# A change to a kernel

A Trainium2 kernel in raw Bass. Each change is traced through the code before it is run; then its result is given, and at the end why.

## The inputs

From the reference program:

~~~python
kernel_name = 'mk_decoder_preln_d1_seqx_r2_9893c3'
~~~

The reference program's inputs, by name, type and shape:

~~~text
x: float32 [8, 512, 512]
ctx_1024: float32 [8, 512, 512]
L0_attn_queries: float32 [4, 128, 512]
L0_attn_combiners: float32 [4, 512, 128]
L0_xattn_Wq: float32 [512, 512]
L0_xattn_bq: float32 [512]
L0_xattn_Wk: float32 [512, 512]
L0_xattn_bk: float32 [512]
L0_xattn_Wv: float32 [512, 512]
L0_xattn_bv: float32 [512]
L0_ffn_router_w: float32 [512, 16]
L0_ffn_router_b: float32 [16]
L0_ffn_w_gate: float32 [16, 512, 704]
L0_ffn_w_up: float32 [16, 512, 704]
L0_ffn_w_down: float32 [16, 704, 512]
L0_ffn_sw_gate: float32 [512, 704]
L0_ffn_sw_up: float32 [512, 704]
L0_ffn_sw_down: float32 [704, 512]
~~~

## The kernel

This version passes the check below. Parts that the changes do not touch are left out, as marked.

~~~python
from contextlib import ExitStack
import concourse.bass as bass
from concourse import mybir
F32 = mybir.dt.float32
F32R = mybir.dt.float32r
BF16 = mybir.dt.bfloat16
I32 = mybir.dt.int32
U32 = mybir.dt.uint32
U16 = mybir.dt.uint16
ALU = mybir.AluOpType
ACT = mybir.ActivationFunctionType
AX_X = mybir.AxisListType.X
P = 128
B, S, D = 8, 512, 512
NT = S // P
NC = D // P
H = NC
N = B * S
E, K, F = 16, 2, 704
CAP = -(-5 * N * K // (4 * E))
ET = CAP // P
NSLOT = E * ET
FC = -(-F // P)
FH = F - (FC - 1) * P
GU = 2 * (FC - 1) + 1
WC = GU + FC
PAD = CAP
EPS = 1e-5
SCALE = float(D) ** -0.5
BANKS = 8
ROWS = 98
XS = 3
def three_pass(pe, out, parts):
    last = None
    todo = []
    for lh, ll, rh, rl in parts:
        todo += [(lh, rh), (lh, rl), (ll, rh)]
    for i, (left, right) in enumerate(todo):
        last = pe.matmul(out, left, right, start=(i == 0), stop=(i == len(todo) - 1))
    return last
def build(nc, a):
    Y = nc.dram_tensor("tokens_normed", (N + PAD, 2 * D), U16, kind="Internal").ap()
    slots = nc.dram_tensor("slots", (E * CAP, 2), F32, kind="Internal").ap()
    with ExitStack() as ctx:
        def sb(name, shape, dt):
            return ctx.enter_context(nc.sbuf_tensor(name, shape, dt))
        base, _ = nc.bump_sbuf(ROWS * D * 4)
        placed = []
        def at(row, shape, dt=F32):
            placed.append(row)
            return nc.alloc_sbuf_tensor_at(f"buffer{len(placed)}", [P] + shape, dt, offset=base + int(row * D * 4))
        shared = {
# ... lines 53 to 55 left out
            "ps": [ctx.enter_context(nc.psum_tensor(f"ps{i}", [P, 512], F32)) for i in range(BANKS)],
# ... lines 57 to 59 left out
def phase1(nc, ctx, a, Y, shared, at):
    out = a["out"]
    ident, slot_list, slots = shared["ident"], shared["slot_list"], shared["slots"]
    ps = shared["ps"]
    def sb(name, shape, dt):
        return ctx.enter_context(nc.sbuf_tensor(name, shape, dt))
    def sem(name):
        return ctx.enter_context(nc.semaphore(name))
    BANK = {"Y1T": (0, 1, 2, 3), "V": (4, 5, 6, 7), "Q": (4, 5, 6, 7), "G": (1,), "YT": (2, 3, 4, 5),
            "T": (6, 7, 0, 1), "SC": (2, 3, 4, 5), "M": (7,), "PT": (0, 1, 2, 3), "A": (5, 6, 7, 0), "PV": (1, 2, 3, 4),
            "W": (5, 6, 7, 0), "KR": (4,), "QB": (2,), "LP": (6,), "LX": (7,), "X": (7,)}
    def bank_of(step, b, i=0):
        return ps[BANK[step][i]]
    s_mm = {k: ctx.enter_context(nc.semaphore(f"s_mm_{k}")) for k in BANK}
    s_ev = {k: ctx.enter_context(nc.semaphore(f"s_ev_{k}")) for k in BANK}
    def filled(eng, step, b, i=0):
        eng.wait_ge(s_mm[step], len(BANK[step]) * b + i + 1)
    def drained(eng, step, b, i=0):
        if 0 <= b < B:
            eng.wait_ge(s_ev[step], len(BANK[step]) * b + i + 1)
    WH, WL = at(22, [NC, D], F32R), at(26, [NC, D], F32R)
    VWH, VWL = at(30, [NC, D], F32R), at(34, [NC, D], F32R)
    QT = at(0, [H, H, P])
    CT = at(4, [H, H * P])
    key_row, bv_all = at(50, [D]), at(51, [D])
    rw = sb("rw", [P, NC, E], F32)
    rwp = sb("rwp", [P, NC, 2 * E], F32R)
    logits_T = sb("logits_T", [2 * E, S], F32)
    rb_all = sb("rb_all", [P, E], F32)
    bias_col = sb("bias_col", [P, 2 * NC], F32)
    qbias = sb("qbias", [P, 2 * NC + 1], F32)
    before = sb("before", [P, P], BF16)
# ... lines 92 to 100 left out
    G = at(12, [H * P])
    M = at(13, [H * P])
# ... lines 103 to 109 left out
    vh, vl = at(76, [NT, D], F32R), at(80, [NT, D], F32R)
# ... lines 111 to 113 left out
    def halves(b, t):
        return halves_last[t] if b == B - 1 else halves_rows[t % 2]
    def token_rows(first, odd, even, shape, dt=F32):
        parts = [at(row, shape, dt) for row in (first, odd, even)]
        return lambda b: parts[0 if b == 0 else 1 if b % 2 else 2]
# ... lines 119 to 122 left out
    def turned(b, t):
        return turned_rows[t] if b else turned_first[t]
    def token_halves(b, t):
        return tw(b)[:, :, t * P:(t + 1) * P].bitcast(U16).rearrange("p c (n two) -> p c n two", two=2)
# ... lines 127 to 145 left out
    s_w, s_small = sem("s_w"), sem("s_small")
# ... lines 147 to 153 left out
    s_vh = sem("s_vh")
# ... lines 155 to 167 left out
    s_cnt = sem("s_cnt")
    def sync(sp):
        def load_x(b):
            if b >= XS:
                sp.wait_ge(s_out, 16 * (b - XS + 1))
            sp.dma_start(x[b % XS][:], a["x"][b].rearrange("(t p) d -> p t d", p=P)).then_inc(s_x[b % XS], 16)
        for dst, src in ((bias_col[:, 0:NC], a["bq"].rearrange("(c p) -> p c", p=P)),
                         (bias_col[:, NC:2 * NC], a["bk"].rearrange("(c p) -> p c", p=P)),
                         (bv_all[:], a["bv"].partition_broadcast(P)),
                         (rb_all[:], a["rb"].partition_broadcast(P)),
                         (rw[:], a["rw"].rearrange("(c p) e -> p c e", p=P))):
            with nc.allow_non_contiguous_dma(reason="a few columns of biases"):
                sp.dma_start(dst, src).then_inc(s_small, 16)
        for j in range(NC):
            rows = slice(j * P, (j + 1) * P)
            sp.dma_start(wq_raw[:, j, :], a["WqT"][rows, :]).then_inc(s_wqk[j], 16)
            sp.dma_start(wk_raw[:, j, :], a["WkT"][rows, :]).then_inc(s_wqk[j], 16)
            if j == NC - 2:
                load_x(0)
        sp.dma_start(wv_raw[:], a["Wv"].rearrange("(c p) n -> p c n", p=P)).then_inc(s_wv, 16)
        sp.dma_start(CT[:], a["CT"]).then_inc(s_w, 16)
        sp.dma_start(QT[:], a["QT"]).then_inc(s_w, 16)
        def step(name, b):
            if name == "C":
                if b >= 1:
                    sp.wait_ge(s_cl, NC * b)
                sp.dma_start(craw[:], a["ctxT"][b].rearrange("(c p) k -> p c k", p=P)).then_inc(s_c, 16)
                if b == 0:
                    for first in range(1, XS):
                        load_x(first)
            if name == "TURN":
                if b == 0:
                    sp.wait_ge(s_out, 16 * (B - 1))
                    for stored in s_yout:
                        sp.wait_ge(stored, 16 * NT * (B - 1) // 2)
                for t in range(NT):
                    sp.dma_start_transpose(turned(b, t)[:], Y[b * S + t * P:b * S + (t + 1) * P, :])\
                        .then_inc(s_turn, 16)
            if name == "PV":
                rows = slice(b * S, (b + 1) * S)
                sp.wait_ge(s_base, NT * (b + 1))
                sp.wait_ge(s_out, 16 * b)
                sp.dma_start(out[rows, :].rearrange("(t p) d -> p t d", p=P), x[b % XS][:]).then_inc(s_out, 16)
                for t in range(NT):
                    sp.wait_ge(s_halves, NT * b + t + 1)
                    sp.dma_start(Y[b * S + t * P:b * S + (t + 1) * P, :],
                                 halves(b, t)[:].rearrange("p two d -> p (two d)")).then_inc(s_yout[t % 2], 16)
                if b + XS < B:
                    load_x(b + XS)
        return step
    def gpsimd(pool):
        n_pool = [0]
        def link(ins):
            n_pool[0] += 1
            ins.then_inc(s_pool, 1)
            pool.wait_ge(s_pool, n_pool[0])
# ... lines 224 to 235 left out
        for k in range(K):
            pool.iota(pairs[:, :, k, :, 0].bitcast(I32), [[S, B], [P, NT]], 0, 1).then_inc(s_const, 1)
        pool.memset(vh[:, 0, :].bitcast(F32), 0.0).then_inc(s_zero, 1)
        pool.wait_ge(s_zero, 1)
        for dst, dt in ((Y, U16), (out, F32)):
# ... lines 241 to 249 left out
        def step(name, b):
            if name == "C":
                if b >= 1:
                    filled(pool, "SC", b - 1, NT - 1)
                for c in range(NC):
                    pool.wait_ge(s_ch, NC * b + c + 1)
                    pool.tensor_tensor(cl[:, c, :], craw[:, c, :], ch[:, c, :].bitcast(F32),
                                       ALU.subtract).then_inc(s_cl, 1)
            if name == "PV":
                if b < B - 2:
                    pool.wait_ge(s_stat[0], b + 3)
                else:
                    drained(pool, "V", b + 1, NT - 1)
                for t in range(NT):
                    pool.wait_ge(s_y2, NT * b + t + 1)
                    pool.tensor_tensor(x[b % XS][:, t, :], x[b % XS][:, t, :], y2[:, t, :],
                                       ALU.add).then_inc(s_base, 1)
                if b == B - 1:
                    pool.wait_ge(s_ttop, NT)
                    pool.wait_ge(s_tlow, NT)
                for t in range(NT):
                    n = NT * b + t
                    if n >= 2:
                        pool.wait_ge(s_yout[t % 2], 16 * (n // 2))
                    words = y2[:, t, :].bitcast(U16).rearrange("p (d two) -> p d two", two=2)
                    for half in range(2):
                        last = pool.tensor_copy(halves(b, t)[:, half, :], words[:, :, 1 - half])
                    last.then_inc(s_halves, 1)
            if name == "LN1":
                for t in range(NT):
                    pool.wait_ge(s_y1, NT * b + t + 1)
                    pool.tensor_tensor(x[b % XS][:, t, :], x[b % XS][:, t, :], bv_all[:], ALU.add)\
                        .then_inc(s_xb, 1)
            if name == "SCATTER":
                pool.wait_ge(s_pair, 2 * (b + 1))
                if b == 0:
                    pool.wait_ge(s_fill, 16)
                for k in range(K):
                    for t in range(NT):
                        pool.indirect_dma_start(slots[:, :], bass.IndirectOffsetOnAxis(ap=slot_u[:, b, k, t:t + 1], axis=0),
                                                pairs[:, b, k, t, :], None, bounds_check=E * CAP - 1,
                                                oob_is_err=False).then_inc(s_scat, 16)
        return step
    def scalar(act):
        def copy(dst, src):
            return act.activation(dst, src, ACT.Copy)
        def normalise(k, dst, b, done):
            act.wait_ge(s_stat[k], b + 1)
            for t in range(NT):
                act.activation(dst[:, t, :], x[b % XS][:, t, :], ACT.Identity, bias=shift[k][:, t:t + 1],
                               scale=rstd[k][:, t:t + 1]).then_inc(done, 1)
        def normalise_x2(b):
            if b >= 1:
                act.wait_ge(s_halves, NT * b)
                act.wait_ge(s_base, NT * b)
            normalise(2, y2, b, s_y2)
        def step(name, b):
# ... lines 307 to 365 left out
            if name == "G":
                filled(act, "G", b)
                bank = bank_of("G", b, 0)
                copy(G[:], bank[:]).then_inc(s_ev["G"], 1)
                for c in range(NC):
                    filled(act, "YT", b, c)
                    bank = bank_of("YT", b, c)
                    copy(yT[:, c, :], bank[:]).then_inc(s_ev["YT"], 1)
            if name == "SC":
                for t in range(NT):
# ... lines 376 to 378 left out
                    act.activation(prob[:, t, :], bank[:], ACT.Exp, bias=nbias[:, t:t + 1],
                                         scale=SCALE, accum_out=rsum[:, t:t + 1]).then_inc(s_ev["SC"], 1)
            if name == "PT":
                for c in range(NT):
                    filled(act, "PT", b, c)
                    bank = bank_of("PT", b, c)
                    copy(ph[:, c, :], bank[:]).then_inc(s_ph, 1)
            if name == "C":
                act.wait_ge(s_c, 16 * (b + 1))
                if b >= 1:
                    filled(act, "SC", b - 1, NT - 1)
                for c in range(NC):
                    copy(ch[:, c, :], craw[:, c, :]).then_inc(s_ch, 1)
            if name == "V":
                for t in range(NT):
                    filled(act, "V", b, t)
                    bank = bank_of("V", b, t)
                    copy(vh[:, t, :], bank[:]).then_inc(s_vh, 1)
                    if t == 1 and b >= 1:
                        normalise_x2(b - 1)
        return step
    def vector(dve):
        n_dve = [0]
        def link(ins):
            n_dve[0] += 1
            ins.then_inc(s_dve, 1)
            dve.wait_ge(s_dve, n_dve[0])
        def inverse_deviation(k):
            link(dve.tensor_tensor(veps[:], mv[:, :, 1], eps_col[:].to_broadcast([P, NT]), ALU.add))
            link(dve.scalar_tensor_tensor(rstd[k][:].bitcast(I32), veps[:].bitcast(I32), 1, flip[:],
                                          ALU.logical_shift_right, ALU.bitwise_xor))
            link(dve.tensor_tensor(rstd[k][:].bitcast(I32), rstd[k][:].bitcast(I32), magic[:], ALU.add))
            for _ in range(3):
                link(dve.tensor_tensor(rt[:], rstd[k][:], rstd[k][:], ALU.mult))
                link(dve.scalar_tensor_tensor(rt[:], rt[:], -0.5, veps[:], ALU.mult, ALU.mult))
                link(dve.scalar_tensor_tensor(rstd[k][:], rt[:], 1.5, rstd[k][:], ALU.add, ALU.mult))
        def statistics(b, t):
            return dve.bn_stats(stats[:, t, :], x[b % XS][:, t, :])
        def deviations(k, b, used, counted=False):
            if not counted:
                for t in range(NT):
                    last = statistics(b, t)
                link(last)
            for t in range(NT):
                last = dve.bn_aggr(mv[:, t, :], stats[:, t, :])
            link(last)
            dve.wait_ge(used, NT * b)
            inverse_deviation(k)
            dve.scalar_tensor_tensor(shift[k][:], mv[:, :, 0], -1.0, rstd[k][:], ALU.mult, ALU.mult)\
                .then_inc(s_stat[k], 1)
        def key_row_ready(b):
            dve.wait_ge(s_y1, NT * (b + 1))
            if b >= 1:
                filled(dve, "PT", b - 1, NT - 1)
        def key_row_and_statistics(b, t):
            last = dve.tensor_tensor_reduce(krow_products[:, t, :], y[:, t, :], key_row[:], 1.0, 0.0,
                                            ALU.mult, ALU.add, krow[:, t:t + 1])
            if b + 1 < B:
                if t == 0:
                    dve.wait_ge(s_x[(b + 1) % XS], 16 * ((b + 1) // XS + 1))
                last = statistics(b + 1, t)
            if t == NT - 1:
                link(last)
        def key_row_bias():
            dve.tensor_tensor(krow[:], krow[:], qbias[:, 2 * NC:2 * NC + 1].to_broadcast([P, NT]), ALU.add)\
                .then_inc(s_krow, 1)
# ... lines 445 to 449 left out
        def step(name, b):
# ... lines 451 to 460 left out
            if name == "WV":
# ... lines 462 to 465 left out
                dve.wait_ge(s_rw, 1)
                dve.tensor_tensor(rwp[:, :, E:2 * E], rw[:], rwp[:, :, 0:E].bitcast(F32), ALU.subtract).then_inc(s_rw, 1)
            if name == "TOK":
                dve.wait_ge(s_turn, 16 * NT * (b + 1))
                for t in range(NT):
                    dve.tensor_copy(token_halves(b, t)[:, :, :, 0], turned(b, t)[:, NC:2 * NC, :]).then_inc(s_tlow, 1)
                for t in range(NT):
                    cols = slice(t * P, (t + 1) * P)
                    dve.wait_ge(s_th, NT * b + t + 1)
                    dve.tensor_tensor(tl(b)[:, :, cols], tw(b)[:, :, cols], th(b)[:, :, cols].bitcast(F32),
                                      ALU.subtract).then_inc(s_tl, 1)
            if name == "QB":
                filled(dve, "QB", 0)
                bank = bank_of("QB", b, 0)
                dve.tensor_copy(qbias[:], bank[:, 0:2 * NC + 1]).then_inc(s_ev["QB"], 1)
                drained(dve, "QB", 0)
            if name == "ST0":
# ... lines 483 to 490 left out
            if name == "A":
                for t in range(NT):
                    filled(dve, "A", b, t)
                    bank = bank_of("A", b, t)
                    dve.tensor_tensor(x[b % XS][:, t, :], bank[:], x[b % XS][:, t, :], ALU.add).then_inc(s_ev["A"], 1)
            if name == "LN1":
                drained(dve, "A", b, NT - 1)
                deviations(1, b, s_y1)
            if name == "V":
                if b >= 1:
                    key_row_ready(b)
                for t in range(NT):
                    if b >= 1:
                        key_row_and_statistics(b, t)
                    dve.wait_ge(s_vh, NT * b + t + 1)
                    bank = bank_of("V", b, t)
                    dve.tensor_tensor(vl[:, t, :], bank[:], vh[:, t, :].bitcast(F32), ALU.subtract)\
                        .then_inc(s_ev["V"], 1)
                if b >= 1:
                    key_row_bias()
            if name == "Y1T":
                for c in range(NC):
                    dve.wait_ge(s_y1h, NC * b + c + 1)
                    filled(dve, "Y1T", b, c)
                    bank = bank_of("Y1T", b, c)
                    dve.tensor_tensor(y1l[:, c, :], bank[:], y1h[:, c, :].bitcast(F32), ALU.subtract)\
                        .then_inc(s_ev["Y1T"], 1)
            if name == "Q":
                for c in range(NC):
# ... lines 520 to 522 left out
                    dve.scalar_tensor_tensor(ql[:, c, :], bank[:], qbias[:, 2 * c:2 * c + 1],
                                               qh[:, c, :].bitcast(F32), ALU.add, ALU.subtract)\
                        .then_inc(s_ev["Q"], 1)
            if name == "SC":
                dve.wait_ge(s_krow, b + 1)
                for t in range(NT):
# ... lines 529 to 532 left out
                    dve.tensor_scalar(nbias[:, t:t + 1], mr[:, t:t + 1], krow[:, t:t + 1], -SCALE,
                                      ALU.subtract, ALU.mult).then_inc(s_nb, 1)
            if name == "PT":
                for c in range(NT):
# ... lines 537 to 539 left out
                    dve.tensor_tensor(pl[:, c, :], bank[:], ph[:, c, :].bitcast(F32), ALU.subtract)\
                        .then_inc(s_ev["PT"], 1)
            if name == "PV":
                drained(dve, "SC", b, NT - 1)
# ... lines 544 to 605 left out
    def tensor(pe):
        def f32_group(out, pairs):
            for i, (left, right) in enumerate(pairs):
                last = pe.matmul(out, left, right, start=(i == 0), stop=(i == len(pairs) - 1))
            return last
        def transposes(step, b, src, c):
            for t in range(NT):
                last = pe.transpose(bank_of(step, b, c)[:, t * P:(t + 1) * P], src[:, t, c * P:(c + 1) * P],
                                    ident[:])
            last.then_inc(s_mm[step], 1)
        pe.wait_ge(s_const, 8)
        def step(name, b):
            if name == "INIT":
# ... lines 619 to 625 left out
                pe.wait_ge(s_bkb, 1)
                pe.wait_ge(s_small, 16 * 5)
                f32_group(bank_of("KR", b)[:], [(M[:, j * P:(j + 1) * P], wq_raw[:, j, :])
                                                for j in range(NC)]).then_inc(s_mm["KR"], 1)
# ... lines 630 to 637 left out
            if name == "V":
                if b == 0:
                    pe.wait_ge(s_wh, NC + 1)
                pe.wait_ge(s_cl, NC * (b + 1))
                drained(pe, "PV", b - 1, 3)
                drained(pe, "A", b, 2)
                for t in range(NT):
                    cols = slice(t * P, (t + 1) * P)
                    parts = [(ch[:, c, cols], cl[:, c, cols], VWH[:, c, :], VWL[:, c, :]) for c in range(NC)]
                    three_pass(pe, bank_of("V", b, t)[:], parts).then_inc(s_mm["V"], 1)
            if name == "Y1T":
                pe.wait_ge(s_y1, NT * (b + 1))
                if b == 0:
# ... lines 651 to 654 left out
                    transposes("Y1T", b, y, c)
            if name == "Q":
                drained(pe, "Y1T", b, NC - 1)
                if b == 0:
                    drained(pe, "W", 0, NC - 1)
                for c in range(NC):
                    drained(pe, "V", b, c)
                    cols = slice(c * P, (c + 1) * P)
                    parts = [(WH[:, j, cols], WL[:, j, cols], y1h[:, j, :], y1l[:, j, :]) for j in range(NC)]
                    three_pass(pe, bank_of("Q", b, c)[:], parts).then_inc(s_mm["Q"], 1)
            if name == "LP":
                pe.wait_ge(s_tl, NT * (b + 1))
                drained(pe, "LP", b - 1)
# ... lines 668 to 696 left out
                              start=True, stop=True).then_inc(s_mm["T"], 1)
            if name == "SC":
                drained(pe, "Q", b, NC - 1)
                drained(pe, "YT", b + 1, 3)
                for t in range(NT):
                    cols = slice(t * P, (t + 1) * P)
                    three_pass(pe, bank_of("SC", b, t)[:], [(qh[:, c, cols], ql[:, c, cols], ch[:, c, :], cl[:, c, :])
                                                            for c in range(NC)]).then_inc(s_mm["SC"], 1)
            if name == "X":
                pe.wait_ge(s_pick, b + 1)
                drained(pe, "LX", b)
                pe.wait_ge(s_cnt, b)
                for t in range(NT):
# ... lines 710 to 731 left out
                        cols = slice(h * P, (h + 1) * P)
                        last = pe.matmul(bank_of("A", b, t)[:, cols], yT[:, h, t * P:(t + 1) * P], M[:, cols],
                                         start=True, stop=True)
                    last.then_inc(s_mm["A"], 1)
            if name == "PV":
                drained(pe, "PT", b, NT - 1)
                for t in range(NT):
                    cols = slice(t * P, (t + 1) * P)
                    three_pass(pe, bank_of("PV", b, t)[:], [(ph[:, c, cols], pl[:, c, cols], vh[:, c, :], vl[:, c, :])
                                                            for c in range(NT)]).then_inc(s_mm["PV"], 1)
        return step
    return {"sync": sync, "gpsimd": gpsimd, "scalar": scalar, "vector": vector, "tensor": tensor,
            "filled": filled, "drained": drained, "s_cl": s_cl, "s_krow": s_krow, "s_xb": s_xb, "s_base": s_base,
            "s_yout": s_yout, "s_out": s_out, "s_scat": s_scat, "s_turn": s_turn, "s_ttop": s_ttop, "s_tlow": s_tlow,
            "s_tl": s_tl, "th": th, "tl": tl}
def phase2(nc, ctx, a, Y, shared, at, attn):
    out = a["out"]
    slot_list, slots = shared["slot_list"], shared["slots"]
    filled, drained = attn["filled"], attn["drained"]
    RING = 22
    RAW = 6
    TMP = 3
    TURN_AT = RAW + 4
    def sem(name):
        return ctx.enter_context(nc.semaphore(name))
    ps = shared["ps"]
    gate_bank = [ps[0], ps[2]]
    up_bank = [ps[1], ps[3]]
# ... lines 760 to 764 left out
    xp = [at(62 + t, [2 * NC, P], U16) for t in range(ET)]
    xh, xl, xw = at(52, [NC, CAP], F32R), at(84, [NC, CAP], F32R), at(84, [NC, CAP])
    hh, hl = at(68, [FC, CAP], F32R), at(75.5, [FC - 1, CAP], F32R)
    silu = [at(row, [512]) for row in (50, 67, 83)]
    ht = [at(row, [512]) for row in (96, 97, 51)]
    ost = at(89, [ET, D])
    s_raw = [sem(f"t_raw{i}") for i in range(RAW)]
    s_wh, s_wl = sem("t_wh"), sem("t_wl")
    s_xg, s_xp, s_xtop, s_xlow = sem("t_xg"), sem("t_xp"), sem("t_xtop"), sem("t_xlow")
    s_xh, s_xl = sem("t_xh"), sem("t_xl")
    s_gu, s_silu, s_ht, s_hh, s_hl = sem("t_gu"), sem("t_silu"), sem("t_ht"), sem("t_hh"), sem("t_hl")
    s_down, s_ost = sem("t_down"), sem("t_ost")
    s_list = sem("t_list")
    s_add = [sem(f"t_add{i}") for i in range(ET)]
    groups = [(0, g, NT, g == B - 1) for g in range(B)] + [(1 + e, e, ET, True) for e in range(E)]
    NG = len(groups)
    tiles_of = [tiles for _, _, tiles, _ in groups]
    tiles_before = [sum(tiles_of[:g]) for g in range(NG + 1)]
    gathered = [sum(tiles for job, _, tiles, _ in groups[:g] if job > 0) for g in range(NG + 1)]
    def cuts(g):
        n = tiles_of[g] * P
        return [(0, n)] if n <= 512 else [(0, n // 2), (n // 2, n // 2)]
    units = [(g, c, j) for g in range(NG) for c in range(FC) for j in range(len(cuts(g)))]
    unit_no = {u: n for n, u in enumerate(units)}
    n_chunks = (1 + E) * WC
    FIRST = RING - RAW
    ahead = {"V": [("WEIGHTS", (0, 2))], "Q": [("WEIGHTS", (2, 6)), ("TURN", 0)], "SC": [("WEIGHTS", (6, 8))],
             "PT": [("TOK", 0), ("WEIGHTS", (8, FIRST))]}
    order = []
    for i in range(-1, B):
        steps = [("Y1T", i), ("V", i), ("ST0", i + 1), ("LN0", i + 1), ("INIT", i + 1), ("Q", i), ("G", i + 1),
                 ("T", i + 1), ("WV", i + 1), ("QB", i + 1), ("SC", i), ("M", i + 1), ("PT", i),
                 ("C", i + 1), ("A", i + 1), ("LN1", i + 1), ("PV", i), ("LN2", i)]
        if i == -1:
            steps.remove(("C", 0))
            steps.insert(steps.index(("WV", 0)), ("C", 0))
            steps.append(("V", 0))
        if i == 0:
            steps.remove(("V", 0))
        for name, b in steps:
# ... lines 805 to 820 left out
    def ring_slot_free(eng, n):
        if n < 4:
            filled(eng, "A", B - 1, NT - 1)
        elif n < 6:
            eng.wait_ge(attn["s_cl"], NC * B)
        elif n < 8:
            eng.wait_ge(attn["s_out"], 16 * (B - 2))
        elif n < 16:
            filled(eng, "Q", B - 1, NC - 1)
        else:
            for stored in attn["s_yout"]:
                eng.wait_ge(stored, 16 * NT * B // 2)
            if n >= 17:
                eng.wait_ge(s_gu, unit_no[(0, FC - 1, 0)] + 1)
    def split_after(g, step):
        job, _, _, last = groups[g]
        if g == 0 and step == 3:
            return list(range(FIRST, WC))
        if g == 1 and step == 3:
            return list(range(WC, RING))
        if not last:
            return []
        done = range(GU, WC) if step == "down" else range(2 * step, min(2 * step + 2, GU))
        return [job * WC + i + RING for i in done if job * WC + i + RING < n_chunks]
    def wait_last_use(eng, n):
        job, i = divmod(n, WC)
        g = B - 1 + job
        if i < GU:
            eng.wait_ge(s_gu, unit_no[(g, i // 2, len(cuts(g)) - 1)] + 1)
        else:
            eng.wait_ge(s_down, tiles_before[g + 1])
    def adds_of(g, t):
        return sum(tiles > t for tiles in tiles_of[:g])
    def rows_of(c):
        return P if c < FC - 1 else FH
    def tail(g):
        after = tiles_of[g + 1] if g + 1 < NG and groups[g + 1][0] > 0 else 0
        for t in range(max(tiles_of[g], after)):
            if t < after:
                yield "x", g + 1, t
            if t < tiles_of[g]:
                yield "down", g, t
    def halves_of(t):
        return xw[:, :, t * P:(t + 1) * P].bitcast(U16).rearrange("p c (n two) -> p c n two", two=2)
    def expert_tokens_free(eng, g):
        eng.wait_ge(s_gu, unit_no[(g - 1, FC - 1, len(cuts(g - 1)) - 1)] + 1)
    def sync(sp):
        step = attn["sync"](sp)
        def turn_tokens(g):
            sp.wait_ge(s_xg, 16 * gathered[g + 1])
            if gathered[g]:
                sp.wait_ge(s_xtop, gathered[g])
                sp.wait_ge(s_xlow, gathered[g])
            for t in range(ET):
                sp.dma_start_transpose(xp[t][:], xn[:, t, :]).then_inc(s_xp, 16)
        def load_tokens(g):
            sp.wait_ge(attn["s_ttop"], NT * g)
            sp.wait_ge(attn["s_tlow"], NT * g)
            if g >= 2:
                sp.wait_ge(s_gu, unit_no[(g - 2, FC - 1, 0)] + 1)
            step("TURN", g)
        def load_weights(n):
            if n >= RAW:
                sp.wait_ge(s_wl, n - RAW + 1)
            elif n == 0:
                filled(sp, "M", B - 1)
            job, i = divmod(n, WC)
            sp.dma_start(wraw[n % RAW][:], a["wts"][job, :, i * D:(i + 1) * D]).then_inc(s_raw[n % RAW], 16)
# ... lines 889 to 896 left out
                step(name, b)
        for stored in attn["s_yout"]:
            sp.wait_ge(stored, 16 * NT * B // 2)
        sp.wait_ge(attn["s_out"], 16 * B)
        for g in range(1, B):
            load_tokens(g)
            if g == 3:
                for n in range(RING, RING + RAW):
                    load_weights(n)
        sp.wait_ge(attn["s_scat"], 16 * K * NT * B)
        sp.dma_start(slot_list[:].rearrange("p (e t) k -> p e (t k)", e=E),
                     slots.rearrange("(e p t) k -> p e (t k)", e=E, t=ET)).then_inc(s_list, 16)
        for n in range(RING, n_chunks):
# ... lines 910 to 915 left out
    def gpsimd(pool):
        step = attn["gpsimd"](pool)
        def split(n):
            pool.wait_ge(s_wh, n + 1)
            pool.tensor_tensor(wl[n % RING][:], wraw[n % RAW][:], wh[n % RING][:].bitcast(F32),
                               ALU.subtract).then_inc(s_wl, 1)
        def rows_at(e, t):
            return bass.IndirectOffsetOnAxis(ap=slot_list[:, e * ET + t, 0:1].bitcast(U32), axis=0)
        def gather(g):
            if g == B:
                pool.wait_ge(s_gu, unit_no[(B - 2, FC - 1, 0)] + 1)
            else:
                pool.wait_ge(s_xp, 16 * gathered[g])
            for t in range(ET):
                pool.indirect_dma_start(xn[:, t, :], None, Y[:, :], rows_at(groups[g][1], t),
                                        bounds_check=N + PAD - 1).then_inc(s_xg, 16)
# ... lines 932 to 937 left out
        for g, (job, part, tiles, last) in enumerate(groups):
            if g >= B and g + 1 < NG:
                gather(g + 1)
            for c in range(FC):
                for n in split_after(g, c):
                    split(n)
                if (g, c) in scatter_after:
                    step("SCATTER", scatter_after[g, c])
                if (g, c) == (B - 1, 1):
                    for stored in attn["s_yout"]:
                        pool.wait_ge(stored, 16 * NT * B // 2)
                    pool.wait_ge(s_list, 16)
                    gather(B)
            for t in range(tiles):
                pool.wait_ge(s_ost, tiles_before[g] + t + 1)
# ... lines 953 to 966 left out
    def scalar(act):
        step = attn["scalar"](act)
        def copy(dst, src):
            return act.activation(dst, src, ACT.Copy)
        def split(n):
            act.wait_ge(s_raw[n % RAW], 16 * (n // RAW + 1))
            if n >= RING:
                wait_last_use(act, n - RING)
            else:
                ring_slot_free(act, n)
            copy(wh[n % RING][:], wraw[n % RAW][:]).then_inc(s_wh, 1)
        def x_top(g, t):
            copy(halves_of(t)[:, :, :, 1], xp[t][:, 0:NC, :]).then_inc(s_xtop, 1)
        def x_hi(g, t):
            cols = slice(t * P, (t + 1) * P)
            n = gathered[g] + t
            act.wait_ge(s_xtop, n + 1)
            act.wait_ge(s_xlow, n + 1)
            copy(xh[:, :, cols], xw[:, :, cols]).then_inc(s_xh, 1)
        def h_hi(u):
            g, c, j = units[u]
            first, n = cuts(g)[j]
            act.wait_ge(s_ht, u + 1)
            copy(hh[0:rows_of(c), c, first:first + n], ht[u % TMP][0:rows_of(c), 0:n]).then_inc(s_hh, 1)
        for name, b in order:
            if name == "WEIGHTS":
                for n in range(*b):
                    split(n)
            elif name not in ("RAW",):
                step(name, b)
        act.wait_ge(attn["s_xb"], NT * B)
        for g in range(NG):
            for c in range(FC):
                for j, (first, n) in enumerate(cuts(g)):
                    u = unit_no[(g, c, j)]
                    if u >= TMP:
                        act.wait_ge(s_ht, u - TMP + 1)
                    act.wait_ge(s_gu, u + 1)
                    bank = gate_bank[u % 2] if c < FC - 1 else up_bank[u % 2]
# ... lines 1006 to 1028 left out
    def vector(dve):
        step = attn["vector"](dve)
        def x_low(g, t):
            dve.tensor_copy(halves_of(t)[:, :, :, 0], xp[t][:, NC:2 * NC, :]).then_inc(s_xlow, 1)
        def x_lo(g, t):
            n = gathered[g] + t
            dve.wait_ge(s_xh, n + 1)
            cols = slice(t * P, (t + 1) * P)
            dve.tensor_tensor(xl[:, :, cols], xw[:, :, cols], xh[:, :, cols].bitcast(F32), ALU.subtract)\
                .then_inc(s_xl, 1)
        def h_lo(u):
            g, c, j = units[u]
            first, n = cuts(g)[j]
            rows = rows_of(c)
            lo = hl[:, c] if c < FC - 1 else hh[FH:P, c]
            dve.wait_ge(s_hh, u + 1)
            dve.tensor_tensor(lo[:, first:first + n], ht[u % TMP][0:rows, 0:n],
                              hh[0:rows, c, first:first + n].bitcast(F32), ALU.subtract).then_inc(s_hl, 1)
        for name, b in order:
            if name not in ("RAW", "WEIGHTS"):
                step(name, b)
        for g, (job, part, _, _) in enumerate(groups):
            for c in range(FC):
                for j, (first, n) in enumerate(cuts(g)):
                    u = unit_no[(g, c, j)]
                    if u >= TMP:
                        dve.wait_ge(s_hl, u - TMP + 1)
                    dve.wait_ge(s_silu, u + 1)
                    rows = slice(0, P) if c < FC - 1 else slice(FH, 2 * FH)
                    dve.tensor_tensor(ht[u % TMP][0:rows_of(c), 0:n], up_bank[u % 2][rows, 0:n],
                                      silu[u % TMP][0:rows_of(c), 0:n], ALU.mult).then_inc(s_ht, 1)
                    if u > unit_no[(g, 0, 0)]:
                        h_lo(u - 1)
                    for name, b in router.get((g, c), []):
                        step(name, b)
            h_lo(u)
            for what, gx, t in tail(g):
                if what == "x":
                    if t == 0:
                        dve.wait_ge(s_xp, 16 * gathered[gx + 1])
                        expert_tokens_free(dve, gx)
                        x_low(gx, t)
                    if t + 1 < ET:
                        x_low(gx, t + 1)
                    x_lo(gx, t)
                    continue
                n = tiles_before[g] + t
                dve.wait_ge(s_down, n + 1)
                if n == 0:
                    dve.wait_ge(attn["s_out"], 16 * B)
                if adds_of(g, t):
                    dve.wait_ge(s_add[t], 16 * adds_of(g, t))
                if job == 0:
                    dve.tensor_copy(ost[:, t, :], down_bank[n % 2][:]).then_inc(s_ost, 1)
                else:
                    if n == tiles_before[B]:
                        dve.wait_ge(s_list, 16)
                    gate = slot_list[:, part * ET + t, 1:2]
                    dve.tensor_scalar(ost[:, t, :], down_bank[n % 2][:], gate, None, ALU.mult).then_inc(s_ost, 1)
    def tensor(pe):
        step = attn["tensor"](pe)
# ... lines 1090 to 1144 left out
def kernel(x, ctx_1024, L0_attn_queries, L0_attn_combiners, L0_xattn_Wq, L0_xattn_bq, L0_xattn_Wk, L0_xattn_bk,
# ... lines 1146 to 1150 left out
    def chunks(gate, up, down):
        j = gate.shape[0]
        full = (FC - 1) * P
        g = gate.reshape(j, NC, P, F)
        u = up.reshape(j, NC, P, F)
        pairs = np.stack([g[..., :full].reshape(j, NC, P, FC - 1, P), u[..., :full].reshape(j, NC, P, FC - 1, P)], 4)
        pairs = pairs.transpose(0, 2, 3, 4, 1, 5).reshape(j, P, (GU - 1) * D)
        mixed = np.concatenate([g[..., full:], u[..., full:]], 3).transpose(0, 2, 1, 3).reshape(j, P, D)
        d = np.concatenate([down, down[:, F - FH:]], 1).reshape(j, FC, P, D).transpose(0, 2, 1, 3)
        return np.concatenate([pairs, mixed, d.reshape(j, P, FC * D)], 2)
# ... lines 1161 to 1177 left out
    args = {k: nc.dram_tensor(f"in_{k}", v.shape, F32, kind="ExternalInput").ap() for k, v in arrays.items()}
    args["out"] = nc.dram_tensor("out_tokens", (N + PAD, D), F32, kind="ExternalOutput").ap()
# ... lines 1180 to 1183 left out
~~~

## The check

Each version is built for the chip and then run in the instruction-level simulator with its race detector on. The run must end, and the outputs must be finite and agree with the reference within bounds. A version can fail by a data race, a semaphore race, a deadlock, NaN or inf, wrong values, a read of memory that it has not written, or a refusal by the build. The simulator fills memory that was never written with NaN and refuses most reads of bytes that still belong to an earlier tile.

## Change 1, to the kernel above

~~~diff
--- before.py
+++ after.py
@@ -68,6 +68,11 @@
     BANK = {"Y1T": (0, 1, 2, 3), "V": (4, 5, 6, 7), "Q": (4, 5, 6, 7), "G": (1,), "YT": (2, 3, 4, 5),
             "T": (6, 7, 0, 1), "SC": (2, 3, 4, 5), "M": (7,), "PT": (0, 1, 2, 3), "A": (5, 6, 7, 0), "PV": (1, 2, 3, 4),
             "W": (5, 6, 7, 0), "KR": (4,), "QB": (2,), "LP": (6,), "LX": (7,), "X": (7,)}
+    LATE = {"V1": 1, "V2": 2, "V3": 3}
+    def value_tiles(name, b):
+        if name == "V":
+            return range(NT) if b < B - 1 else [0]
+        return [LATE[name]] if name in LATE else []
     def bank_of(step, b, i=0):
         return ps[BANK[step][i]]
     s_mm = {k: ctx.enter_context(nc.semaphore(f"s_mm_{k}")) for k in BANK}
@@ -171,17 +176,20 @@
             if b >= XS:
                 sp.wait_ge(s_out, 16 * (b - XS + 1))
             sp.dma_start(x[b % XS][:], a["x"][b].rearrange("(t p) d -> p t d", p=P)).then_inc(s_x[b % XS], 16)
-        for dst, src in ((bias_col[:, 0:NC], a["bq"].rearrange("(c p) -> p c", p=P)),
-                         (bias_col[:, NC:2 * NC], a["bk"].rearrange("(c p) -> p c", p=P)),
-                         (bv_all[:], a["bv"].partition_broadcast(P)),
-                         (rb_all[:], a["rb"].partition_broadcast(P)),
-                         (rw[:], a["rw"].rearrange("(c p) e -> p c e", p=P))):
-            with nc.allow_non_contiguous_dma(reason="a few columns of biases"):
-                sp.dma_start(dst, src).then_inc(s_small, 16)
+        def small_loads():
+            for dst, src in ((bias_col[:, 0:NC], a["bq"].rearrange("(c p) -> p c", p=P)),
+                             (bias_col[:, NC:2 * NC], a["bk"].rearrange("(c p) -> p c", p=P)),
+                             (bv_all[:], a["bv"].partition_broadcast(P)),
+                             (rb_all[:], a["rb"].partition_broadcast(P)),
+                             (rw[:], a["rw"].rearrange("(c p) e -> p c e", p=P))):
+                with nc.allow_non_contiguous_dma(reason="a few columns of biases"):
+                    sp.dma_start(dst, src).then_inc(s_small, 16)
         for j in range(NC):
             rows = slice(j * P, (j + 1) * P)
             sp.dma_start(wq_raw[:, j, :], a["WqT"][rows, :]).then_inc(s_wqk[j], 16)
             sp.dma_start(wk_raw[:, j, :], a["WkT"][rows, :]).then_inc(s_wqk[j], 16)
+            if j == 0:
+                small_loads()
             if j == NC - 2:
                 load_x(0)
         sp.dma_start(wv_raw[:], a["Wv"].rearrange("(c p) n -> p c n", p=P)).then_inc(s_wv, 16)
@@ -259,7 +267,7 @@
                 if b < B - 2:
                     pool.wait_ge(s_stat[0], b + 3)
                 else:
-                    drained(pool, "V", b + 1, NT - 1)
+                    drained(pool, "V", b + 1, 0)
                 for t in range(NT):
                     pool.wait_ge(s_y2, NT * b + t + 1)
                     pool.tensor_tensor(x[b % XS][:, t, :], x[b % XS][:, t, :], y2[:, t, :],
@@ -389,13 +397,12 @@
                     filled(act, "SC", b - 1, NT - 1)
                 for c in range(NC):
                     copy(ch[:, c, :], craw[:, c, :]).then_inc(s_ch, 1)
-            if name == "V":
-                for t in range(NT):
-                    filled(act, "V", b, t)
-                    bank = bank_of("V", b, t)
-                    copy(vh[:, t, :], bank[:]).then_inc(s_vh, 1)
-                    if t == 1 and b >= 1:
-                        normalise_x2(b - 1)
+            for t in value_tiles(name, b):
+                filled(act, "V", b, t)
+                bank = bank_of("V", b, t)
+                copy(vh[:, t, :], bank[:]).then_inc(s_vh, 1)
+                if t == (1 if b < B - 1 else 0) and b >= 1:
+                    normalise_x2(b - 1)
         return step
     def vector(dve):
         n_dve = [0]
@@ -496,18 +503,23 @@
             if name == "LN1":
                 drained(dve, "A", b, NT - 1)
                 deviations(1, b, s_y1)
+            def residual(t):
+                dve.wait_ge(s_vh, NT * b + t + 1)
+                bank = bank_of("V", b, t)
+                dve.tensor_tensor(vl[:, t, :], bank[:], vh[:, t, :].bitcast(F32), ALU.subtract)\
+                    .then_inc(s_ev["V"], 1)
             if name == "V":
                 if b >= 1:
                     key_row_ready(b)
                 for t in range(NT):
                     if b >= 1:
                         key_row_and_statistics(b, t)
-                    dve.wait_ge(s_vh, NT * b + t + 1)
-                    bank = bank_of("V", b, t)
-                    dve.tensor_tensor(vl[:, t, :], bank[:], vh[:, t, :].bitcast(F32), ALU.subtract)\
-                        .then_inc(s_ev["V"], 1)
+                    if t in value_tiles(name, b):
+                        residual(t)
                 if b >= 1:
                     key_row_bias()
+            if name in LATE:
+                residual(LATE[name])
             if name == "Y1T":
                 for c in range(NC):
                     dve.wait_ge(s_y1h, NC * b + c + 1)
@@ -641,7 +653,10 @@
                 pe.wait_ge(s_cl, NC * (b + 1))
                 drained(pe, "PV", b - 1, 3)
                 drained(pe, "A", b, 2)
-                for t in range(NT):
+            if name in LATE:
+                drained(pe, "Q", b, LATE[name])
+            if name == "V" or name in LATE:
+                for t in value_tiles(name, b):
                     cols = slice(t * P, (t + 1) * P)
                     parts = [(ch[:, c, cols], cl[:, c, cols], VWH[:, c, :], VWL[:, c, :]) for c in range(NC)]
                     three_pass(pe, bank_of("V", b, t)[:], parts).then_inc(s_mm["V"], 1)
@@ -658,7 +673,8 @@
                 if b == 0:
                     drained(pe, "W", 0, NC - 1)
                 for c in range(NC):
-                    drained(pe, "V", b, c)
+                    if b < B - 1 or c == 0:
+                        drained(pe, "V", b, c)
                     cols = slice(c * P, (c + 1) * P)
                     parts = [(WH[:, j, cols], WL[:, j, cols], y1h[:, j, :], y1l[:, j, :]) for j in range(NC)]
                     three_pass(pe, bank_of("Q", b, c)[:], parts).then_inc(s_mm["Q"], 1)
@@ -700,6 +716,8 @@
                 drained(pe, "YT", b + 1, 3)
                 for t in range(NT):
                     cols = slice(t * P, (t + 1) * P)
+                    if (b, t) == (B - 1, NT - 1):
+                        drained(pe, "V", b, 1)
                     three_pass(pe, bank_of("SC", b, t)[:], [(qh[:, c, cols], ql[:, c, cols], ch[:, c, :], cl[:, c, :])
                                                             for c in range(NC)]).then_inc(s_mm["SC"], 1)
             if name == "X":
@@ -735,6 +753,7 @@
                     last.then_inc(s_mm["A"], 1)
             if name == "PV":
                 drained(pe, "PT", b, NT - 1)
+                drained(pe, "V", b, NT - 1)
                 for t in range(NT):
                     cols = slice(t * P, (t + 1) * P)
                     three_pass(pe, bank_of("PV", b, t)[:], [(ph[:, c, cols], pl[:, c, cols], vh[:, c, :], vl[:, c, :])
@@ -768,6 +787,9 @@
     silu = [at(row, [512]) for row in (50, 67, 83)]
     ht = [at(row, [512]) for row in (96, 97, 51)]
     ost = at(89, [ET, D])
+    IN_PSUM = [ps[6], ps[7]]
+    def product_of(u):
+        return IN_PSUM[u % 2] if units[u][0] >= B - 1 else ht[u % TMP]
     s_raw = [sem(f"t_raw{i}") for i in range(RAW)]
     s_wh, s_wl = sem("t_wh"), sem("t_wl")
     s_xg, s_xp, s_xtop, s_xlow = sem("t_xg"), sem("t_xp"), sem("t_xtop"), sem("t_xlow")
@@ -789,12 +811,15 @@
     n_chunks = (1 + E) * WC
     FIRST = RING - RAW
     ahead = {"V": [("WEIGHTS", (0, 2))], "Q": [("WEIGHTS", (2, 6)), ("TURN", 0)], "SC": [("WEIGHTS", (6, 8))],
-             "PT": [("TOK", 0), ("WEIGHTS", (8, FIRST))]}
+             "V3": [("TOK", 0), ("WEIGHTS", (8, FIRST))]}
     order = []
     for i in range(-1, B):
         steps = [("Y1T", i), ("V", i), ("ST0", i + 1), ("LN0", i + 1), ("INIT", i + 1), ("Q", i), ("G", i + 1),
                  ("T", i + 1), ("WV", i + 1), ("QB", i + 1), ("SC", i), ("M", i + 1), ("PT", i),
                  ("C", i + 1), ("A", i + 1), ("LN1", i + 1), ("PV", i), ("LN2", i)]
+        if i == B - 1:
+            steps = [("Y1T", i), ("V", i), ("Q", i), ("V1", i), ("SC", i), ("V2", i), ("PT", i), ("V3", i), ("PV", i),
+                     ("LN2", i)]
         if i == -1:
             steps.remove(("C", 0))
             steps.insert(steps.index(("WV", 0)), ("C", 0))
@@ -825,8 +850,10 @@
             eng.wait_ge(attn["s_cl"], NC * B)
         elif n < 8:
             eng.wait_ge(attn["s_out"], 16 * (B - 2))
+        elif n < 12:
+            filled(eng, "Q", B - 1, NC - 1)
         elif n < 16:
-            filled(eng, "Q", B - 1, NC - 1)
+            filled(eng, "V", B - 1, NT - 1)
         else:
             for stored in attn["s_yout"]:
                 eng.wait_ge(stored, 16 * NT * B // 2)
@@ -836,8 +863,8 @@
         job, _, _, last = groups[g]
         if g == 0 and step == 3:
             return list(range(FIRST, WC))
-        if g == 1 and step == 3:
-            return list(range(WC, RING))
+        if g == 3 and step in range(RING - WC):
+            return [WC + step]
         if not last:
             return []
         done = range(GU, WC) if step == "down" else range(2 * step, min(2 * step + 2, GU))
@@ -900,7 +927,7 @@
         sp.wait_ge(attn["s_out"], 16 * B)
         for g in range(1, B):
             load_tokens(g)
-            if g == 3:
+            if g == 5:
                 for n in range(RING, RING + RAW):
                     load_weights(n)
         sp.wait_ge(attn["s_scat"], 16 * K * NT * B)
@@ -943,7 +970,7 @@
                     split(n)
                 if (g, c) in scatter_after:
                     step("SCATTER", scatter_after[g, c])
-                if (g, c) == (B - 1, 1):
+                if (g, c) == (B - 1, 3):
                     for stored in attn["s_yout"]:
                         pool.wait_ge(stored, 16 * NT * B // 2)
                     pool.wait_ge(s_list, 16)
@@ -987,7 +1014,7 @@
             g, c, j = units[u]
             first, n = cuts(g)[j]
             act.wait_ge(s_ht, u + 1)
-            copy(hh[0:rows_of(c), c, first:first + n], ht[u % TMP][0:rows_of(c), 0:n]).then_inc(s_hh, 1)
+            copy(hh[0:rows_of(c), c, first:first + n], product_of(u)[0:rows_of(c), 0:n]).then_inc(s_hh, 1)
         for name, b in order:
             if name == "WEIGHTS":
                 for n in range(*b):
@@ -1042,7 +1069,7 @@
             rows = rows_of(c)
             lo = hl[:, c] if c < FC - 1 else hh[FH:P, c]
             dve.wait_ge(s_hh, u + 1)
-            dve.tensor_tensor(lo[:, first:first + n], ht[u % TMP][0:rows, 0:n],
+            dve.tensor_tensor(lo[:, first:first + n], product_of(u)[0:rows, 0:n],
                               hh[0:rows, c, first:first + n].bitcast(F32), ALU.subtract).then_inc(s_hl, 1)
         for name, b in order:
             if name not in ("RAW", "WEIGHTS"):
@@ -1051,17 +1078,19 @@
             for c in range(FC):
                 for j, (first, n) in enumerate(cuts(g)):
                     u = unit_no[(g, c, j)]
-                    if u >= TMP:
-                        dve.wait_ge(s_hl, u - TMP + 1)
+                    depth = len(IN_PSUM) if g >= B - 1 else TMP
+                    if u >= depth:
+                        dve.wait_ge(s_hl, u - depth + 1)
                     dve.wait_ge(s_silu, u + 1)
                     rows = slice(0, P) if c < FC - 1 else slice(FH, 2 * FH)
-                    dve.tensor_tensor(ht[u % TMP][0:rows_of(c), 0:n], up_bank[u % 2][rows, 0:n],
+                    dve.tensor_tensor(product_of(u)[0:rows_of(c), 0:n], up_bank[u % 2][rows, 0:n],
                                       silu[u % TMP][0:rows_of(c), 0:n], ALU.mult).then_inc(s_ht, 1)
                     if u > unit_no[(g, 0, 0)]:
                         h_lo(u - 1)
+                    if c == FC - 1 and j == len(cuts(g)) - 1:
+                        h_lo(u)
                     for name, b in router.get((g, c), []):
                         step(name, b)
-            h_lo(u)
             for what, gx, t in tail(g):
                 if what == "x":
                     if t == 0:
~~~

### Trace

1. The hunks, in order.
 - `LATE` and `value_tiles`: at b=7, V is cut into tile 0 plus V1, V2, V3.
 - `small_loads`: five DMAs on `s_small` move behind the j=0 weight loads.
 - Pool PV: the wait for b=6 falls from `V` tile 3 to tile 0.
 - Act V: copies per `value_tiles`; `normalise_x2(6)` follows tile 0.
 - DVE V: `residual` per tile, `vl`, `s_ev["V"]`.
 - PE V/LATE: banks 4 to 7 with a Q wait; Q drops its V waits for c>=1 at b=7; SC t=3 gains a V wait; PV gains a V wait.
 - `IN_PSUM`, `product_of`: ps[6], ps[7] replace `ht` from group 7 on.
 - `ahead`: TOK and WEIGHTS (8,16) move from PT to V3; an explicit order for i=7.
 - `ring_slot_free`: slots 12..15 wait for V. `split_after`: chunks 17..21 move to group 3. Sync preloads at g=5. The gather moves to (7,3).
 - `h_hi`, `h_lo` and the DVE product use `product_of`, with depth 2; the last `h_lo` moves before the router steps.

2. `small_loads`. Each DMA still adds 16 to `s_small`; the total is 80, and PE waits `16 * 5`. The j loads use `s_wqk[j]`, which is separate. The five sources and destinations are unchanged. The full sum of 80 is what the printed PE line waits on.

3. Semaphore counts for V at b=7. PE issues tiles 0,1,2,3 in the order V, V1, V2, V3, so `s_mm["V"]` goes 29,30,31,32. Act waits `filled(act,"V",7,t)` = 28+t+1, then raises `s_vh` 29..32. DVE waits `NT*b+t+1` and raises `s_ev["V"]` in the same sequence. All three take the names from one `order`. For b<7, `range(NT)` gives the old loop.

4. Banks at b=7. V tile 0 goes to bank 4 after `drained(pe,"PV",6,3)`. Q c=0 takes bank 4 after V tile 0 drains. Does Q c=1 hit bank 5 while A still uses it? A's tiles 0,1,2 sit in banks 5,6,7, and V already waited `drained(pe,"A",b,2)`, so all three are clear.
 V1 writes bank 5 after `drained(Q,7,1)`, V2 bank 6 after tile 2, V3 bank 7 after tile 3. SC tile 3 also uses bank 5 and now waits `drained(pe,"V",b,1)`, value 30. SC tile 2 uses bank 4, emptied by `drained(pe,"Q",b,NC-1)`. PT uses 0..3, V3 uses 7: disjoint.

5. Does that SC wait block? Act and DVE both meet V1 before SC. Their V1 work needs only PE's V1, issued before SC. It is met.

6. `vh`/`vl` lifetime. PE read the old tiles in PV 6, which V waits to be drained. The new reader PV 7 has `drained(pe,"V",b,NT-1)`, value 32, which covers every copy and subtract. For b<7 the same wait is met by the earlier V.

7. `ch`, `cl`, `VWH`, `VWL` are now read later. There is no C 8. Could `ph`/`pl` share bytes with `ch`? C b+1 refills `ch` before PV b reads `ph` in ordinary trips, so no sharing is possible there. `VWH`/`VWL` are rows 30..37. Eight ring slots of two one-row halves would cover rows 22..37, so slots 8..11 suit `WH`/`WL` and 12..15 suit `VWH`/`VWL`, the latter now behind `filled(eng,"V",B-1,NT-1)`. The `wh`/`wl` placement is left out, so the mapping is inferred.

8. TOK 0 writes `tw`, `th`, `tl` of batch 0, whose rows are left out. It moves later, to V3. If those rows held `ch`, the position relative to V3 would matter; whether `ahead` entries go before or after their step is also left out. No printed line shows an overlap. Pool PV 7 waits `s_ttop` and `s_tlow` of 4, and TOK still precedes PV.

9. Act splits 12..15 wait for `s_mm["V"]` 32. PE's V3 waits only for Q evacuation and sits behind PT, whose evacuations act performs earlier. Whether the splits precede or follow act's V3 copy, PE can reach V3.

10. Pool PV 6 now waits for V tile 0 (29). Data safety of x[0] tile t comes from `s_y2`, raised after act has read that tile; DVE's statistics precede `s_stat[2]`, which act waited. `normalise_x2(6)` keeps its `s_halves` and `s_base` waits of 24. In DVE's V 7, four `key_row_and_statistics` calls run with one residual between them; the link at t=3 precedes `key_row_bias`, so `krow` is ordered.

11. Chunks. WC = 11+6 = 17, RING-WC = 5, so (3,0)..(3,4) give 17..21. Group 0 still splits 16, group 7 starts at 22: ascending. First use of 17 is group 8. Sync loads 22..27 after `load_tokens(5)`, which waits for group 3's c=5. Load 27 needs `s_wl` 22, meaning chunk 21, split at (3,4). Pool gets there without those loads.

12. Does the gather at (7,3) deadlock with sync? Splits up to c=3 are 22..29. Load 31 needs `s_wl` 26, chunk 25, at (7,1). `TURN_AT = RAW + 4` = 10; the loop using it is left out. Counted from RING the turn falls at n=32, after load 31, so chunks 28 and 29 are in place. Counted otherwise, at 28 or below, split 28 would stall. The old gather after chunk 25 matches RAW+4 counted from RING. SCATTER can only be earlier relative to the new point.

13. PSUM products. DVE writes fp32 to ps[6]/ps[7] with one PSUM input (`up_bank`) and one SBUF input (`silu`). `h_lo` has one PSUM input and `hh` in SBUF. As the Trainium skill states under PSUM, VectorE may take at most one tensor input from PSUM and must write 4-byte dtypes; both hold. Widths are 512 or 320 floats, within a bank.
 Unit u waits `s_hl` >= u-1, meaning `h_lo(u-2)` is done, which itself waited act's `h_hi(u-2)`. Meanwhile act may read the product of u-1 in the other bank. `h_lo(u)` waits `s_hh`, so DVE and act do not read one bank together. The skill makes any two engines on one bank and quadrant a collision; these waits separate them.

14. The router's steps on banks 6 and 7 are LP, LX, X. Does the router for batch 7 run in group 7? The `router` table is left out. `down_bank` is also left out, though gate/up use 0..3. If batch 7's router ends in group 6, DVE's own step consumes X before group 7. The B-1 threshold fits this, but no printed line proves it.

15. The moved `h_lo(u)`. In the last unit, DVE now waits `s_hh` of u before its router steps at (g,5). Act raises it in `h_hi(u)`, whose place is left out. If act ran a (g,5) router step first and that step waited on DVE, a cycle would form. Counts are sound: after the last unit `s_hl` = u+1, and the next group's first unit needs u or less, so no duplicate or gap arises.

16. Weighing: printed semaphores, banks and operand rules close for the attention split, the ring and the products. The riskiest new access is the product in ps[6]/ps[7]; `dve.wait_ge(s_hl, u - depth + 1)` closes its reuse. Residual risks are a router overlap in group 7 (a race), and a hang from step 15 or step 12, all in unseen lines. The forecast is a pass.

Verdict before the run: it passes the check (chance of passing: 75 in 100).

### Result

The version passed the check. It also gave the right result on a Trainium2 chip.

## Why change 1 passed

A near version failed with a data race:

~~~text
PsumBankConflict: PSUM bank conflict (core 0): PE WRITE(ps5) and the earlier Activation READ(ps5) both use PSUM bank 5, partitions 0-31, and nothing orders them: the earlier instruction is Activation instruction #369 and engine PE is only synchronized with Activation instructions through #364.
Prior Instruction I-3651 : ACT Activation wait:S[s_mm_V]>=30 out=[dt.float32r@buffer27_75_set+512:[[2048, 128], [1, 512]]] in=[dt.float32@ps5_set:[[512, 128], [1, 512]], 0, 1, 0] func=ActivationFunctionType.Copy  update:S[s_vh]++1
[cut]
~~~

From that version to this one:

~~~diff
--- before.py
+++ after.py
@@ -717,4 +717,6 @@
                 for t in range(NT):
                     cols = slice(t * P, (t + 1) * P)
+                    if (b, t) == (B - 1, NT - 1):
+                        drained(pe, "V", b, 1)
                     three_pass(pe, bank_of("SC", b, t)[:], [(qh[:, c, cols], ql[:, c, cols], ch[:, c, :], cl[:, c, :])
                                                             for c in range(NC)]).then_inc(s_mm["SC"], 1)
@@ -752,4 +754,5 @@
             if name == "PV":
                 drained(pe, "PT", b, NT - 1)
+                drained(pe, "V", b, NT - 1)
                 for t in range(NT):
                     cols = slice(t * P, (t + 1) * P)
@@ -809,5 +812,5 @@
     FIRST = RING - RAW
     ahead = {"V": [("WEIGHTS", (0, 2))], "Q": [("WEIGHTS", (2, 6)), ("TURN", 0)], "SC": [("WEIGHTS", (6, 8))],
-             "PT": [("TOK", 0), ("WEIGHTS", (8, FIRST))]}
+             "V3": [("TOK", 0), ("WEIGHTS", (8, FIRST))]}
     order = []
     for i in range(-1, B):
@@ -848,6 +851,8 @@
         elif n < 8:
             eng.wait_ge(attn["s_out"], 16 * (B - 2))
+        elif n < 12:
+            filled(eng, "Q", B - 1, NC - 1)
         elif n < 16:
-            filled(eng, "Q", B - 1, NC - 1)
+            filled(eng, "V", B - 1, NT - 1)
         else:
             for stored in attn["s_yout"]:
~~~

The easiest place to break is bank 5 in the last batch. Cutting V into four steps puts V1 between Q and SC, and SC tile 3 also writes bank 5, because `BANK` gives `"V": (4, 5, 6, 7)` and `"SC": (2, 3, 4, 5)`. V1's product is still to be read there by ScalarE (`copy(vh[:, t, :], bank[:])`) and by VectorE in `residual(1)`. The older waits in SC, on Q and YT, say nothing about V1.

The line that keeps it right is `drained(pe, "V", b, 1)` at `(b, t) == (B - 1, NT - 1)`. It waits for `s_ev["V"]` to reach 4·7+1+1 = 30. `residual(1)` raises it to that after waiting for `s_vh` 30, so both reads are over.

The near version lacked this line. Its message names a PE write and an Activation read of ps5; the read waits `S[s_mm_V]>=30`, which is V tile 1 of batch 7. PE was synchronized only through Activation #364, not #369. The PE instruction is not printed, but the order of the last batch fixes it: after V1, the next step that writes bank 5 is SC, with its tile 3.

The bank rule comes from the message and from the Trainium skill's PSUM page, where such an overlap is a hardware error. The new waits for PV and ring slots 12 to 15 guard other data; no run shows what their absence alone would do.

The trace in hindsight. Step 4 decided it: it paired V1 with SC tile 3 on bank 5 and closed the pair with the wait of 30; step 5 showed that this wait can be met. 

Steps 7, 8, 9, 12, 14 and 15 rested partly on left-out lines, among them the ring's rows, the rows of `tw`, `th`, `tl` and `ch`, where `ahead` entries fall beside their step, the loop using `TURN_AT`, the `router` table, `down_bank`, and the place of `h_hi`. The pass settles in the simulator that steps 12 and 15 do not hang and that group 7's products in ps[6] and ps[7] meet no router step unordered. The chip run shows a right result there, not that every overlap is excluded.

To carry over. When a PSUM product is moved later in a kernel's order, list each step that now writes its bank after it, and check that each waits for every reader of the product, not just for the waits that covered the old order.
